# A change to a kernel

A Trainium2 kernel in raw Bass. Each change is traced through the code before it is run; then its result is given, and at the end why.

## The inputs

The reference program's inputs, by name, type and shape:

~~~text
x: float32 [4, 1024, 256]
ctx_2048: float32 [4, 77, 512]
mask_BxS2_ik0: int32 [4, 77]
L0_attn_Wq: float32 [256, 256]
L0_attn_bq: float32 [256]
L0_attn_Wk: float32 [256, 256]
L0_attn_bk: float32 [256]
L0_attn_Wv: float32 [256, 256]
L0_attn_bv: float32 [256]
L0_attn_Wo: float32 [256, 256]
L0_attn_bo: float32 [256]
L0_attn_ln_g: float32 [256]
L0_attn_ln_b: float32 [256]
L0_xattn_b: float32 [1]
L0_ffn_router_w: float32 [256, 8]
L0_ffn_up_w: float32 [8, 256, 1024]
L0_ffn_down_w: float32 [8, 1024, 256]
~~~

## The kernel

This version passes the check below. Parts that the changes do not touch are left out, as marked.

~~~python
from contextlib import ExitStack
import concourse.bass as bass
from concourse import mybir
F32 = mybir.dt.float32
F16 = mybir.dt.float16
BF16 = mybir.dt.bfloat16
I32 = mybir.dt.int32
ALU = mybir.AluOpType
ACT = mybir.ActivationFunctionType
AX_X = mybir.AxisListType.X
SUM = bass.bass_isa.ReduceOp.add
P = 128
B, N, C = 4, 1024, 256
CC = C // P
TB = N // P
NT = B * TB
LH, LD = 16, 16
HPC = P // LD
XH, XD = 8, 32
XPC = P // XD
KEYS = 77
CTX = 2 * C
EXP, TOPK, HID = 8, 4, 1024
HC = HID // P
SLOTS = 256
SB = SLOTS // P
ETILES = (TOPK * B * N + EXP * (SLOTS - 1)) // SLOTS
EBLOCKS = ETILES * SB
PAIRS = HC // 2
TRASH = SB * P
ROWS = B * N + TRASH
FLAT = XH * KEYS
FCH = -(-FLAT // P)
ROW = 2 * C + 2 * EXP
LN_EPS = 1e-5
MASKED = -1e30
XSCALE = 64.0
WTARGET = 2.0 ** 14
HTARGET = 2.0 ** 10
PARTS = 4
LOGIT0 = 1024 - 512 - XPC * KEYS
CONST_STEPS = 18 + 3 * FCH
PIECES = 4
EXPONENT = 0x7F800000
TRANS_SETUP = 4 * CC
# ... lines 46 to 53 stand in the diff
SPAN_MAX = max(b - a for a, b in SPAN)
# ... lines 55 to 68 stand in the diff
TILE_T = numbered(0, [("qkv", i) for i in range(TB)] + [u for u in UNITS if u[0] != "values"])
SMALL = numbered(2 * CC + 2, [u for u in UNITS if u[0] != "logits"])
def layer_kernel(nc, x, ctx, mask, Wq, bq, Wk, bk, Wv, bv, Wo, bo, ln_g, ln_b, xb, router, up, down, out):
    rows = nc.dram_tensor("token_rows", [ROWS, ROW // 2], F32, kind="Internal").ap()
    acc = nc.dram_tensor("token_sums", [ROWS, C], F32, kind="Internal").ap()
    with ExitStack() as all_:
        def keep(name, shape, dt):
            return all_.enter_context(nc.sbuf_tensor(name, shape, dt))
        k = {
            "wu": keep("w_up", [P, EXP, 2, CC, HID], F16),
            "wd": keep("w_down", [P, EXP, 2, HC, C], F16),
            "wpow": keep("w_pow", [P, 2 * EXP], F32),
            "rank": keep("rank", [P, EXP, NT], F32),
            "ident": keep("ident", [P, P], F32),
            "ones": keep("ones", [P, P], F32),
            "nhalf": keep("nhalf", [P, TB], F32),
        }
        attention(nc, k, rows, acc, x, ctx, mask, Wq, bq, Wk, bk, Wv, bv, Wo, bo, ln_g, ln_b, xb, router, up, down)
        with ExitStack() as plan:
            def tab(name, shape, dt):
                return plan.enter_context(nc.sbuf_tensor(name, shape, dt))
            k["slot_row"] = tab("slot_row", [P, EBLOCKS], I32)
            k["tile_expert"] = tab("tile_expert", [P, ETILES], I32)
# ... lines 92 to 98 left out
def attention(nc, k, rows, acc, x, ctx, mask, Wq, bq, Wk, bk, Wv, bv, Wo, bo, ln_g, ln_b, xb, router, up, down):
    st = ExitStack()
    with st:
# ... lines 102 to 109 left out
        Q = sb("Q", [P, TB, C])
        KZ = sb("KZ", [P, TB * (ROW // 2)])
        V = sb("V", [P, TB, CC, P + 1])
        K = KZ[:, 0:TB * C].rearrange("p (t c) -> p t c", c=C)
# ... lines 114 to 125 left out
        vx = sb("vx", [P, FCH, SPAN_MAX, XD + 1])
# ... lines 127 to 130 left out
        pr = sb("pr", [P, 2, XH, KEYS])
# ... lines 132 to 151 left out
        cmpa = sb("cmpa", [P, HT, EXP, EXP], BF16)
        cmpb = sb("cmpb", [P, HT, EXP, EXP], BF16)
# ... lines 154 to 168 left out
        zero32 = K[:, 2, :]
# ... lines 170 to 186 left out
        z_ready, x1_ready = sem("z_ready"), sem("x1_ready")
        lg_ready, xm_ready, xmb_ready, s_ready, p_ready = sem("lg_ready"), sem("xm_ready"), sem("xmb_ready"), sem("s_ready"), sem("p_ready")
        xr8_ready, r2_ready, x2_ready = sem("xr8_ready"), sem("r2_ready"), sem("x2_ready")
# ... lines 190 to 193 left out
        passed = {e: sem(f"passed_{i}") for i, e in enumerate((nc.gpsimd, nc.scalar, nc.vector, nc.sync))}
        x_in = x.rearrange("b (t p) c -> b p t c", p=P)
        rows_out = rows[0:B * N, :].rearrange("(b t p) r -> b p t r", p=P, t=TB)
        acc_out = acc[0:B * N, :].rearrange("(b t p) c -> b p t c", p=P, t=TB)
# ... lines 198 to 204 left out
        def trans_count(b, stage, i):
            return TRANS_SETUP + TRANS_BATCH * b + TRANS[stage, i] + 1
        def small_count(b, stage, i):
            return SMALL_SETUP + SMALL_BATCH * b + SMALL[stage, i] + 1
        block = st.enter_context(nc.Block())
        @block.sync
        def _(sp):
            for w, mat in enumerate((Wq, Wk, Wv, Wo)):
                sp.dma_start(w_nat[:, w, :, :], mat.rearrange("(o p) c -> p o c", p=P)).then_inc(setup_loaded, 16)
            for w, vec in enumerate((bq, bk, bv)):
# ... lines 215 to 219 left out
            sp.dma_start(rw[:, :, :], router.rearrange("(c p) e -> p c e", p=P)).then_inc(setup_loaded2, 16)
# ... lines 221 to 223 left out
            def load_values(of_batch):
                for c, p, h, key, n in SEGMENTS:
                    sp.dma_start(vx[p:p + n, c, h - SPAN[c][0], 0:XD], of_batch[key:key + n, C + h * XD:C + (h + 1) * XD]).then_inc(vx_loaded, 16)
# ... lines 227 to 229 left out
            for j in range(SB):
                sp.dma_start(rows[B * N + j * P:B * N + (j + 1) * P, :], zero16).then_inc(rows_stored[j], 16)
                sp.dma_start(acc[B * N + j * P:B * N + (j + 1) * P, :], zero32).then_inc(acc_stored[j], 16)
            sp.wait_ge(trans_ready, TRANS_SETUP)
            sp.dma_start(X[:, :, :], x_in[0]).then_inc(x_loaded, 16)
            def next_piece(b, q):
                sp.wait_ge(w_split, PARTS * (PIECES * b + (q + 1)))
                lone(sp)
                e, src = 2 * b + (q + 1) // 2, (up_in, down_in)[(q + 1) % 2]
                piece = one(src, e) if not isinstance(e, int) else src[e]
                sp.dma_start(W8[:, :].rearrange("p (c h) -> p c h", c=piece.shape[1]), piece).then_inc(w_loaded, 16)
            def store_x2(b, half):
                sp.wait_ge(x2_ready, TB * b + HT * (half + 1))
                lone(sp)
                at = slice(HT * half, HT * (half + 1))
                dst = acc_out[b] if isinstance(b, int) else one(acc_out, b)
                sp.dma_start(dst[:, at, :], Q[:, at, :]).then_inc(acc_stored[half], 16)
            def store_rows(b, half):
                sp.wait_ge(hi_ready, TB * b + HT * (half + 1))
                lone(sp)
                sp.wait_ge(lo_ready, TB * b + HT * (half + 1))
                lone(sp)
                sp.wait_ge(gates_ready, HALVES * b + half + 1)
                lone(sp)
                at = slice(HT * half, HT * (half + 1))
                dst = rows_out[b] if isinstance(b, int) else one(rows_out, b)
                sp.dma_start(dst[:, at, :], KZ[:, :].rearrange("p (t r) -> p t r", t=TB)[:, at, :]).then_inc(rows_stored[half], 16)
            with sp.Fori(0, B - 1) as b:
                next_piece(b, 0)
                next_piece(b, 1)
                next_piece(b, 2)
                sp.wait_ge(small_free, small_count(b, "proj", TB - 1))
                lone(sp)
                sp.dma_start(X[:, :, :], one(x_in, b + 1)).then_inc(x_loaded, 16)
                sp.dma_start(ctx_sb[:, :], one(ctx, b + 1)[:, 0:C]).then_inc(ctx_loaded, 16)
                sp.wait_ge(mask_ready, b + 1)
                lone(sp)
                sp.dma_start(mint[:, :], mask[bass.ds(b + 1, 1), :]).then_inc(mask_loaded, 16)
                store_x2(b, 0)
                store_rows(b, 0)
                store_x2(b, 1)
                load_values(one(ctx, b + 1))
                next_piece(b, 3)
                store_rows(b, 1)
            next_piece(B - 1, 0)
            next_piece(B - 1, 1)
            store_x2(B - 1, 0)
            store_rows(B - 1, 0)
            next_piece(B - 1, 2)
            store_x2(B - 1, 1)
            store_rows(B - 1, 1)
            for half in range(HALVES):
                sp.wait_ge(acc_stored[half], 16 * (B + 1))
                sp.wait_ge(rows_stored[half], 16 * (B + 1))
        @block.gpsimd
        def _(pool):
            steps = [0]
            def done(ins):
                steps[0] += 1
                ins.then_inc(consts, 1)
                pool.wait_ge(consts, steps[0])
            done(pool.memset(ident[:, :], 0.0))
            done(pool.affine_select(out=ident[:, :], in_=ident[:, :], compare_op=ALU.not_equal, fill=1.0,
                                    base=0, pattern=[[-1, P]], channel_multiplier=1))
            done(pool.memset(ones[:, :], 1.0))
            pool.memset(zero16, 0.0).then_inc(zeros_ready, 1)
            pool.memset(zero32, 0.0).then_inc(zeros_ready, 1)
            done(pool.memset(nhalf[:, :], -0.5))
            done(pool.memset(phalf[:, :], 0.5))
            done(pool.memset(one16[:, :], 1.0))
            done(pool.memset(V[:, :, :, P:P + 1], 1.0))
            done(pool.memset(vx[:, :, :, :], 0.0))
            for c, (h0, h1) in enumerate(SPAN):
                col = vx[:, c, 0:h1 - h0, XD]
                done(pool.memset(col, 1.0))
                done(pool.affine_select(out=col, in_=col, compare_op=ALU.is_ge, fill=0.0, base=c * P - h0 * KEYS,
# ... lines 306 to 308 left out
            for tile, heads, d in ((hsel, XPC, XD), (bsel, HPC, LD)):
# ... lines 310 to 333 left out
                                   at[:, 0, part * n:(part + 1) * n], ALU.subtract).then_inc(w_split, 1)
            def inverse_deviation(b, kind, i):
                pool.wait_ge(mv_ready[kind], TB * b + i + 1)
                lone(pool)
                pool.tensor_scalar(ve[:, kind, i:i + 1], mv[:, kind, i, 1:2], LN_EPS, None, ALU.add).then_inc(ve_ready[kind], 1)
                pool.wait_ge(ve_ready[kind], TB * b + i + 1)
                pool.tensor_tensor(rstd[:, kind, i:i + 1], ve[:, kind, i:i + 1], nhalf[:, 0:1], ALU.pow).then_inc(rstd_ready[kind], 1)
            with pool.Fori(0, B) as b:
                pool.wait_ge(mask_loaded, 16 * b + 16)
                lone(pool)
                pool.tensor_scalar(mrow[:, :], mint[:, :], -1.0, 1.0, ALU.mult, ALU.add).then_inc(pool_step, 1)
                pool.wait_ge(pool_step, 1 + b)
                lone(pool)
                for h in range(XPC):
                    ins = pool.tensor_scalar(mbf[:, h, :], mrow[:, :], MASKED, None, ALU.mult)
                ins.then_inc(mask_ready, 1)
                for i in range(TB):
                    if i == 0:
                        pool.wait_ge(small_free, SMALL_SETUP)
                    pool.wait_ge(trans_ready, trans_count(b, "qkv", i))
                    pool.tensor_tensor(X[:, i, :], X[:, i, :], cvec[:, :], ALU.add).then_inc(xc_ready, 1)
                    if i == FIRST_AT:
                        piece_norm(b, 0)
# ... lines 357 to 368 stand in the diff
                        inverse_deviation(b, 2, i)
                    for q in range(1, PIECES):
                        if step == SQUARE_AT[q]:
                            piece_norm(b, q)
                        if step - SPLIT_AT[q] in (0, 1):
                            for part in range(2):
                                split_low(b, q, 2 * (step - SPLIT_AT[q]) + part)
        @block.scalar
        def _(act):
            for w in range(4):
                for o in range(CC):
                    use = w * CC + o
                    act.wait_ge(trans_ready, use + 1)
                    dst = wqkv[:, :, w * C + o * P:w * C + (o + 1) * P] if w < 3 else woT[:, :, o * P:(o + 1) * P]
                    act.activation(dst, trans[use % 2][:, 0:CC, :], ACT.Copy).then_inc(trans_copied, 1)
            def copy_tile(b, stage, i, scale=1.0):
                act.wait_ge(trans_ready, trans_count(b, stage, i))
                act.activation(tT[:, TILE_T[stage, i] % 2, :, :], trans[TRANS[stage, i] % 2][:, 0:CC, :], ACT.Copy, scale=scale).then_inc(trans_copied, 1)
            def copy_probs(b, part, i):
                act.wait_ge(trans_ready, trans_count(b, part, i))
                rows_, at, n = (P, 0, 4) if part == "values" else (FLAT - 4 * P, 4, 1)
                act.activation(pT[0:rows_, i % 2, at:at + n, :], trans[TRANS[part, i] % 2][0:rows_, 0:n, :], ACT.Copy).then_inc(trans_copied, 1)
            def high_place(b, q):
# ... lines 392 to 400 left out
                    act.wait_ge(wsc_ready, PIECES * b + (q + 1))
                lone(act)
                act.activation(high_place(b, q)[:, at], W8[:, at], ACT.Copy, scale=wsc[:, 0:1])
                act.activation(W8[:, at], W8[:, at], ACT.Copy, scale=wsc[:, 0:1]).then_inc(whi_ready, 1)
            def shares(b, half):
                act.wait_ge(le_shift, HALVES * b + half + 1)
                at = slice(HT * half, HT * (half + 1))
                act.activation(le[:, at, :], le[:, at, :], ACT.Exp).then_inc(le_ready, 1)
            with act.Fori(0, B) as b:
                for i in range(TB + 2):
                    if i < TB:
                        copy_tile(b, "qkv", i)
                    if i >= 2:
                        act.wait_ge(qs_ready, TB * b + i - 1)
                        act.activation(Q[:, i - 2, :], Q[:, i - 2, :], ACT.Exp).then_inc(qe_ready, 1)
                    if i == FIRST_AT:
                        square_sum(b, 0)
                    if i - (FIRST_AT + 3) in range(PARTS):
                        split_high(b, 0, i - (FIRST_AT + 3))
                for g in range(2):
                    if g == 0:
                        act.wait_ge(ks_ready, b + 1)
                    else:
# ... lines 424 to 450 stand in the diff
                        if step - SPLIT_AT[q] in (0, 1):
                            split_high(b, q, 2 * (step - SPLIT_AT[q]) + 1)
                shares(b, 1)
        @block.vector
        def _(dve):
            def small_wait(b, s):
                dve.wait_ge(small_ready, SMALL_SETUP + SMALL_BATCH * b + s + 1)
                return small[(SMALL_SETUP + s) % 2]
            dve.wait_ge(setup_loaded2, 16 * 8)
            dve.wait_ge(consts, CONST_STEPS)
            for c in range(CC):
                dve.tensor_scalar(kdiag[:, c, :], ones[:, :], gb[:, 1, c:c + 1], None, ALU.mult).then_inc(lnbb_ready, 1)
            for c in range(CC):
                dve.wait_ge(small_ready, c + 1)
                dve.tensor_tensor(cvec[:, c * P:(c + 1) * P], small[c][:, 0:P], cvec[:, c * P:(c + 1) * P], ALU.add).then_inc(small_free, 1)
            for c in range(CC):
                dve.tensor_scalar(woT[:, c, :], woT[:, c, :], gb[:, 0, c:c + 1], None, ALU.mult).then_inc(woT_ready, 1)
            def scale(b, q):
                n = PIECES * b + q
                at = k["wpow"][:, bass.ds(n, 1)]
                dve.wait_ge(wnorm_ready, n + 1)
                dve.tensor_scalar(wcl[:, :], wnorm[:, :], 1e-18, None, ALU.max).then_inc(wstep, 1)
                dve.wait_ge(wstep, 3 * n + 1)
# ... lines 474 to 479 left out
            def stats(b, kind, i, src):
                n = TB * b + i
                dve.bn_stats(stat[:, kind, i % 2, :], src).then_inc(stat_ready[kind], 1)
                dve.wait_ge(stat_ready[kind], n + 1)
                lone(dve)
                dve.bn_aggr(mv[:, kind, i, :], stat[:, kind, i % 2, :]).then_inc(mv_ready[kind], 1)
            def norm(b, kind, i, tile, ready):
                dve.wait_ge(rstd_ready[kind], TB * b + i + 1)
                dve.tensor_scalar(tile, tile, mv[:, kind, i, 0:1], rstd[:, kind, i:i + 1], ALU.subtract, ALU.mult).then_inc(ready, 1)
            def take_out(b, i):
                n = TB * b + i
                o = small_wait(b, SMALL["out", i])[:, 0:CC * (P + HPC)].rearrange("p (c m) -> p c m", c=CC)
                rd = rden[:, i % 2, :].rearrange("p (c h) -> p c h", c=CC)
                dve.reciprocal(rd, o[:, :, P:P + HPC]).then_inc(rden_ready, 1)
                dve.wait_ge(rden_ready, n + 1)
                dve.tensor_tensor(K[:, i, :].rearrange("p (c h d) -> p c h d", c=CC, h=HPC),
                                  o[:, :, 0:P].rearrange("p c (h d) -> p c h d", h=HPC),
                                  rd.unsqueeze(3).to_broadcast([P, CC, HPC, LD]), ALU.mult).then_inc(small_free, 1)
                dve.wait_ge(small_free, small_count(b, "out", i))
                stats(b, 0, i, K[:, i, :])
            def take_proj(b, i):
                n = TB * b + i
                y = small_wait(b, SMALL["proj", i])
                dve.wait_ge(xc_ready, n + 1)
                dve.tensor_tensor(V[:, i, :, 0:P], y[:, 0:C].rearrange("p (c d) -> p c d", c=CC),
                                  X[:, i, :].rearrange("p (c d) -> p c d", c=CC), ALU.add).then_inc(small_free, 1)
                dve.wait_ge(small_free, small_count(b, "proj", i))
                stats(b, 1, i, V[:, i, :, 0:P])
            def take_logits(b, i):
                n = TB * b + i
                lg = big[i % 2][:, LOGIT0:LOGIT0 + XH * KEYS].rearrange("p (h k) -> p h k", h=XH)
                dve.wait_ge(lg_ready, n + 1)
                dve.tensor_reduce(xm[:, i % 2, :], lg, AX_X, ALU.max).then_inc(xm_ready, 1)
                dve.wait_ge(xm_ready, n + 1)
                dve.tensor_scalar(xmb[:, i % 2, :], xm[:, i % 2, :], bcol[:, 0:1], None, ALU.add).then_inc(xmb_ready, 1)
                dve.wait_ge(xmb_ready, n + 1)
                dve.scalar_tensor_tensor(out=pr[:, i % 2, :, :], in0=lg, scalar=bcol[:, 0:1],
                                         in1=xmb[:, i % 2, :].unsqueeze(2).to_broadcast([P, XH, KEYS]),
                                         op0=ALU.add, op1=ALU.subtract).then_inc(s_ready, 1)
            def take_values(b, i):
                n = TB * b + i
                o = small_wait(b, SMALL["values", i])[:, 0:XH * (XD + 1)].rearrange("p (h m) -> p h m", h=XH)
                dve.reciprocal(xr8[:, i % 2, :].unsqueeze(2), o[:, :, XD:XD + 1]).then_inc(xr8_ready, 1)
                dve.wait_ge(xr8_ready, n + 1)
                dve.tensor_tensor(Q[:, i, :].rearrange("p (h d) -> p h d", h=XH), o[:, :, 0:XD],
                                  xr8[:, i % 2, :].unsqueeze(2).to_broadcast([P, XH, XD]), ALU.mult).then_inc(small_free, 1)
            def take_router(b, i):
                dve.wait_ge(hi_ready, TB * b + i + 1)
                dve.scalar_tensor_tensor(out=XR[:, i, C:2 * C], in0=Q[:, i, :], scalar=XSCALE, in1=XR[:, i, 0:C],
                                         op0=ALU.mult, op1=ALU.subtract).then_inc(lo_ready, 1)
                lg8 = small_wait(b, SMALL["router", i])
                dve.tensor_copy(L[:, i, :], lg8[:, 0:EXP]).then_inc(small_free, 1)
            def choose(b, half):
                at = slice(HT * half, HT * (half + 1))
                dve.wait_ge(small_free, small_count(b, "router", HT * (half + 1) - 1))
                Lh, lmh = L[:, at, :], lm[:, at]
                lj = Lh.unsqueeze(2).to_broadcast([P, HT, EXP, EXP])
                le_ = Lh.unsqueeze(3).to_broadcast([P, HT, EXP, EXP])
# ... lines 538 to 542 left out
                dve.tensor_tensor(le[:, at, :], Lh, lmh.unsqueeze(2).to_broadcast([P, HT, EXP]), ALU.subtract).then_inc(le_shift, 1)
                dve.wait_ge(route_step, r0 + 3)
                dve.tensor_tensor(cmpb[:, :, :, :], cmpb[:, :, :, :], lower[:, :, :].unsqueeze(1).to_broadcast([P, HT, EXP, EXP]), ALU.mult).then_inc(route_step, 1)
# ... lines 546 to 550 left out
                dve.tensor_copy(k["rank"][:, :, bass.ds(TB * b + HT * half, HT)].rearrange("p e t -> p t e"), rk[:, at, :])
            def gates(b, half):
                at = slice(HT * half, HT * (half + 1))
# ... lines 554 to 562 left out
                dve.tensor_tensor(XR[:, at, 2 * C:ROW].bitcast(F32), le[:, at, :],
                                  gsum[:, 1, at].unsqueeze(2).to_broadcast([P, HT, EXP]), ALU.mult).then_inc(gates_ready, 1)
# ... lines 565 to 567 left out
            with dve.Fori(0, B) as b:
# ... lines 569 to 572 left out
                for i in range(TB):
                    n = TB * b + i
                    if i % HT == 0:
                        dve.wait_ge(rows_stored[i // HT], 16 * (b + 1))
                        dve.wait_ge(acc_stored[i // HT], 16 * (b + 1))
                    src = big[i % 2]
                    dve.wait_ge(qkv_ready, n + 1)
                    dve.tensor_tensor(Q[:, i, :], src[:, 0:C], bias[:, 0:C], ALU.add).then_inc(qk_ready, 1)
                    dve.tensor_tensor(K[:, i, :], src[:, C:2 * C], bias[:, C:2 * C], ALU.add).then_inc(qk_ready, 1)
                    dve.tensor_tensor(V[:, i, :, 0:P], src[:, 2 * C:3 * C].rearrange("p (c d) -> p c d", c=CC),
                                      bias[:, 2 * C:3 * C].rearrange("p (c d) -> p c d", c=CC), ALU.add).then_inc(v_ready, 1)
                    q3 = Q[:, i, :].rearrange("p (h d) -> p h d", h=LH)
                    dve.wait_ge(qk_ready, 2 * n + 2)
                    dve.tensor_reduce(qm[:, i % 2, :], q3, AX_X, ALU.max).then_inc(qm_ready, 1)
                    if i == 0:
                        dve.tensor_copy(kmx[:, :], K[:, 0, :]).then_inc(kmx_ready, 1)
                    else:
                        dve.wait_ge(kmx_ready, n)
                        dve.tensor_tensor(kmx[:, :], kmx[:, :], K[:, i, :], ALU.max).then_inc(kmx_ready, 1)
                    dve.wait_ge(qm_ready, n + 1)
                    dve.tensor_tensor(q3, q3, qm[:, i % 2, :].unsqueeze(2).to_broadcast([P, LH, LD]), ALU.subtract).then_inc(qs_ready, 1)
                    if i == FIRST_AT + 2:
                        scale(b, 0)
                km = small_wait(b, CC)
                dve.tensor_reduce(km2[:, :], km[:, 0:C].rearrange("p (c t) -> p c t", c=CC), AX_X, ALU.max).then_inc(small_free, 1)
                dve.wait_ge(small_free, SMALL_SETUP + SMALL_BATCH * b + CC + 1)
                for c in range(CC):
                    dve.tensor_scalar(kdiag[:, c, :], ident[:, :], km2[:, c:c + 1], None, ALU.mult).then_inc(kdiag_ready, 1)
                kb = small_wait(b, CC + 1)
                for g in range(2):
                    dve.tensor_tensor(K[:, 4 * g:4 * g + 4, :], K[:, 4 * g:4 * g + 4, :],
                                      kb[:, 0:C].unsqueeze(1).to_broadcast([P, 4, C]), ALU.subtract
                                      ).then_inc((ks_ready, small_free)[g], 1)
                for c in range(CC):
                    sp_ = small_wait(b, CC + 2 + c)
                    dve.reciprocal(rst[:, c:c + 1], sp_[:, P:P + 1]).then_inc(rst_ready, 1)
                    dve.wait_ge(rst_ready, CC * b + c + 1)
                    dve.scalar_tensor_tensor(out=state[:, c, 0:P].rearrange("p (h d) -> p h d", h=HPC),
                                             in0=sp_[:, 0:P].rearrange("p (h d) -> p h d", h=HPC), scalar=rst[:, c:c + 1],
# ... lines 612 to 642 stand in the diff
        @block.tensor
        def _(pe):
            pe.wait_ge(consts, CONST_STEPS)
            pe.wait_ge(setup_loaded, 16 * 4)
            for w in range(4):
                for o in range(CC):
                    use = w * CC + o
                    if use >= 2:
                        pe.wait_ge(trans_copied, use - 1)
                    for c in range(CC):
                        ins = pe.transpose(trans[use % 2][:, c, :], w_nat[:, w, o, c * P:(c + 1) * P], ident[:, :])
                    ins.then_inc(trans_ready, 1)
            pe.wait_ge(trans_copied, TRANS_SETUP)
            pe.wait_ge(lnbb_ready, CC)
            for half in range(CC):
                for c in range(CC):
                    ins = pe.matmul(small[half][:, 0:P], kdiag[:, c, :], woT[:, c, half * P:(half + 1) * P],
                                    start=(c == 0), stop=(c == CC - 1))
                ins.then_inc(small_ready, 1)
            with pe.Fori(0, B) as b:
                def turn_tile(stage, i, src):
                    pe.wait_ge(trans_copied, trans_count(b, stage, i) - 2)
                    for c in range(CC):
                        ins = pe.transpose(trans[TRANS[stage, i] % 2][:, c, :], src(c), ident[:, :])
                    ins.then_inc(trans_ready, 1)
                def turned(stage, i):
                    pe.wait_ge(trans_copied, trans_count(b, stage, i))
                    return tT[:, TILE_T[stage, i] % 2, :, :]
# ... lines 671 to 673 left out
                def turn(stage, i):
                    if stage == "out":
                        pe.wait_ge(qe_ready, TB * b + i + 1)
                        turn_tile(stage, i, lambda c: Q[:, i, c * P:(c + 1) * P])
                    elif stage == "proj":
                        pe.wait_ge(z_ready, TB * b + i + 1)
                        turn_tile(stage, i, lambda c: K[:, i, c * P:(c + 1) * P])
                    elif stage == "logits":
                        pe.wait_ge(x1_ready, TB * b + i + 1)
                        turn_tile(stage, i, lambda c: V[:, i, c, 0:P])
                    elif stage == "router":
                        pe.wait_ge(x2_ready, TB * b + i + 1)
                        turn_tile(stage, i, lambda c: Q[:, i, c * P:(c + 1) * P])
                    else:
                        pe.wait_ge(p_ready, TB * b + i + 1)
                        flat = pr[:, i % 2, :, :].rearrange("p h k -> p (h k)")
                        for part, chunks in (("values", range(4)), ("values2", range(4, FCH))):
                            pe.wait_ge(trans_copied, trans_count(b, part, i) - 2)
                            for c in chunks:
                                n = min(P, FLAT - c * P)
                                ins = pe.transpose(trans[TRANS[part, i] % 2][0:n, c % 4, :], flat[:, c * P:c * P + n], ident[:, :])
                            ins.then_inc(trans_ready, 1)
                def multiply(stage, i):
                    if stage == "out":
                        qT = turned(stage, i)
                        if i == 0:
                            pe.wait_ge(small_free, SMALL_SETUP + SMALL_BATCH * b + 2 * CC + 2)
                        dst = small_slot(SMALL[stage, i])
                        for c in range(CC):
                            ins = pe.matmul(dst[:, c * (P + HPC):(c + 1) * (P + HPC)], qT[:, c, :], state[:, c, :], start=True, stop=True)
                        ins.then_inc(small_ready, 1)
                    elif stage == "proj":
                        zT = turned(stage, i)
                        if i == 0:
                            pe.wait_ge(woT_ready, CC)
                        dst = small_slot(SMALL[stage, i])
                        for c in range(CC):
                            ins = pe.matmul(dst[:, 0:C], zT[:, c, :], woT[:, c, :], start=(c == 0), stop=(c == CC - 1))
                        ins.then_inc(small_ready, 1)
                    elif stage == "logits":
                        x1T = turned(stage, i)
                        if i == 0:
                            pe.wait_ge(mask_ready, b + 1)
                        if i >= 2:
                            pe.wait_ge(s_ready, TB * b + i - 1)
                        for c in range(CC):
                            dst = big[i % 2][:, LOGIT0 + c * XPC * KEYS:LOGIT0 + (c + 1) * XPC * KEYS]
                            pe.matmul(dst, x1T[:, c, :], kbd[:, c, :, :].rearrange("p h k -> p (h k)"), start=True, stop=False)
                            ins = pe.matmul(dst, one16[:, :], mbf[:, :, :].rearrange("p h k -> p (h k)"), start=False, stop=True)
                        ins.then_inc(lg_ready, 1)
                    elif stage == "values":
                        if i == 0:
                            pe.wait_ge(vx_loaded, 16 * len(SEGMENTS) * (b + 1))
                        pe.wait_ge(trans_copied, trans_count(b, "values2", i))
                        dst = small_slot(SMALL[stage, i])
                        for c, (h0, h1) in enumerate(SPAN):
                            n = min(P, FLAT - c * P)
                            ins = pe.matmul(dst[:, h0 * (XD + 1):h1 * (XD + 1)], pT[0:n, i % 2, c, :],
                                            vx[0:n, c, 0:h1 - h0, :].rearrange("p h d -> p (h d)"),
                                            start=(c == 0), stop=(c == FCH - 1), skip_group_check=True)
                        ins.then_inc(small_ready, 1)
                    else:
                        x2T = turned(stage, i)
                        dst = small_slot(SMALL[stage, i])
                        for c in range(CC):
                            ins = pe.matmul(dst[:, 0:EXP], x2T[:, c, :], rw[:, c, :], start=(c == 0), stop=(c == CC - 1))
                        ins.then_inc(small_ready, 1)
# ... lines 741 to 747 left out
                    if i >= 1:
                        j = i - 1
                        xT = turned("qkv", j)
                        if j >= 2:
                            pe.wait_ge(v_ready, TB * b + j - 1)
                        for c in range(CC):
                            pe.matmul(big[j % 2][:, 0:2 * C], xT[:, c, :], wqkv[:, c, 0:2 * C], start=(c == 0), stop=(c == CC - 1))
                        for c in range(CC):
                            ins = pe.matmul(big[j % 2][:, 2 * C:3 * C], xT[:, c, :], wqkv[:, c, 2 * C:3 * C], start=(c == 0), stop=(c == CC - 1))
                        ins.then_inc(qkv_ready, 1)
                pe.wait_ge(kmx_ready, TB * b + TB)
                km = small_slot(CC)
                for c in range(CC):
                    ins = pe.transpose(km[:, c * P:(c + 1) * P], kmx[:, c * P:(c + 1) * P], ident[:, :])
                ins.then_inc(small_ready, 1)
                pe.wait_ge(kdiag_ready, CC * b + CC)
                pe.matmul(small_slot(CC + 1)[:, 0:C], ones[:, :], kdiag[:, :, :].rearrange("p c t -> p (c t)"),
                          start=True, stop=True).then_inc(small_ready, 1)
                pe.wait_ge(v_ready, TB * b + TB)
                turn(*UNITS[0])
                for c in range(CC):
                    dst = small_slot(CC + 2 + c)
                    for i in range(TB):
                        if c == 0 and i % 4 == 0:
# ... lines 772 to 783 stand in the diff
        def sb(name, shape, dt=F32):
            return st.enter_context(nc.sbuf_tensor(name, shape, dt))
        def sem(name):
            return st.enter_context(nc.semaphore(name))
        PER = N * B // SLOTS
        HALF = NT // 2
        rank, ones, ident = k["rank"], k["ones"], k["ident"]
        chosen = sb("chosen", [P, EXP, NT])
        before = sb("before", [P, P])
        reset = sb("reset", [P, EXP, NT])
        incl = sb("incl", [P, EXP, NT])
        pos = sb("pos", [P, EXP, NT])
        picked = sb("picked", [P, NT, EXP])
        steps256 = sb("steps256", [P, PER])
        cmpt = sb("cmpt", [P, EXP, PER])
        tiles = sb("tiles", [P, EXP])
        endt = sb("endt", [P, EXP])
        start = sb("start", [P, EXP])
        posk = sb("posk", [P, TOPK, NT])
        posi = sb("posi", [P, TOPK, NT], I32)
        hii = sb("hii", [P, TOPK, NT], I32)
        loi = sb("loi", [P, TOPK, NT], I32)
        hif = sb("hif", [P, TOPK, NT], F16)
        lof = sb("lof", [P, TOPK, NT], F16)
        io = sb("io", [P, EBLOCKS], I32)
        iof = sb("iof", [P, EBLOCKS])
        values = sb("values", [P, EBLOCKS, NT], F16)
# ... lines 811 to 836 left out
        def _(pool):
# ... lines 838 to 854 left out
            done(pool.iota(padi[:, :].rearrange("p (t j) -> p t j", j=SB), pattern=[[0, ETILES], [P, SB]],
                           base=B * N + 1, channel_multiplier=1))
# ... lines 857 to 877 left out
        def _(act):
            act.wait_ge(made, MADE_FIRST)
            act.activation(values[:, :, :], iof[:, :].unsqueeze(2).to_broadcast([P, EBLOCKS, NT]), ACT.Copy).then_inc(values_ready, 1)
        @block.vector
        def _(dve):
# ... lines 883 to 925 left out
            for j in range(TOPK):
# ... lines 927 to 930 left out
                dve.tensor_tensor(lo_is[:, :, :], values[:, 0:P, :], lof[:, j, :].unsqueeze(1).to_broadcast([P, P, NT]),
                                  ALU.is_equal).then_inc(is_ready, 1)
                dve.tensor_tensor(hi_hot[:, j % 2, :, :], values[:, :, :], hif[:, j, :].unsqueeze(1).to_broadcast([P, EBLOCKS, NT]),
# ... lines 934 to 956 left out
def experts(nc, k, rows, acc):
    st = ExitStack()
    with st:
# ... lines 960 to 985 left out
        passed = {e: sem(f"tiles_passed_{i}") for i, e in enumerate((nc.gpsimd, nc.scalar))}
# ... lines 987 to 1036 left out
        def _(pe):
# ... lines 1038 to 1076 left out
            def turn(t, par, half, more=True, prior=(True, True)):
                up_products(t, par, half, expert_of(t))
                if more:
                    row_transposes(t + 1, 1 - par, half + par)
                down_products(t - 1, 1 - par, half, expert_of(t - 1), prior[0])
# ... lines 1082 to 1084 left out
            turn(1, 1, 0, prior=(False, True))
            turn(2, 0, 1, prior=(False, True))
            turn(3, 1, 1)
            with pe.Fori(2, (ETILES - 1) // 2) as u:
                for par in range(2):
                    turn(2 * u + par, par, u)
            last = ETILES - 1
            for t in range(2 * (last // 2), ETILES):
                turn(t, t % 2, t // 2, more=t + 1 < ETILES)
# ... lines 1094 to 1168 left out
def last_norm(nc, k, acc, out):
    st = ExitStack()
    with st:
        def sem(name):
            return st.enter_context(nc.semaphore(name))
        GROUPS = B
# ... lines 1175 to 1183 left out
        a = acc[0:B * N, :].rearrange("(t p) c -> p t c", p=P)
# ... lines 1185 to 1217 left out
_OUTS = [((B, N, C), "float32")]
def kernel(**inputs):
# ... lines 1220 to 1229 left out
    for i, (shape, dtype) in enumerate(_OUTS):
# ... lines 1231 to 1235 left out
~~~

## The check

Each version is built for the chip and then run in the instruction-level simulator with its race detector on. The run must end, and the outputs must be finite and agree with the reference within bounds. A version can fail by a data race, a semaphore race, a deadlock, NaN or inf, wrong values, a read of memory that it has not written, or a refusal by the build. The simulator fills memory that was never written with NaN and refuses most reads of bytes that still belong to an earlier tile. The race detector takes semaphore waits and drains, with what follows from them, as order. Queue order serves between TensorE's matmuls and transposes, except in the row-tile case below; on another engine it does not order a compute instruction's write after an earlier compute instruction's read, whatever the distance. It also counts as data races, when nothing orders them, two engines on one PSUM bank and 32-partition quadrant, reads included; two matmuls from different row tiles of one tiling mode into one bank and quadrant; and two Pool instructions in which different Q7 cores both read or both write the same 16 partitions, the cores being counted from each operand's start partition. A wait on an engine's compute instruction covers its earlier compute instructions. Most reads of SBUF or PSUM bytes last written under another tensor's name are refused, padding included.

## Change 1, to the kernel above

~~~diff
--- before.py
+++ after.py
@@ -46,8 +46,8 @@
 TRANS_BATCH = 7 * TB
 SMALL_SETUP = CC
 SMALL_BATCH = CC + 2 + CC + 4 * TB
-STAGES = ("out", "proj", "logits", "values", "router")
-STEPS = TB + len(STAGES) - 1
+LAG = {"out": 0, "proj": 2, "logits": 4, "values": 5, "router": 7}
+STEPS = TB + LAG["router"]
 HALVES = 2
 HT = TB // HALVES
 SPAN = [(c * P // KEYS, -(-min((c + 1) * P, FLAT) // KEYS)) for c in range(FCH)]
@@ -55,14 +55,17 @@
 SEGMENTS = [(c, max(c * P, h * KEYS) - c * P, h, max(c * P, h * KEYS) - h * KEYS,
              min((c + 1) * P, (h + 1) * KEYS) - max(c * P, h * KEYS))
             for c in range(FCH) for h in range(*SPAN[c])]
-SQUARE_AT = {1: 0, 2: 4, 3: 8}
-SCALE_AT = {1: 1, 2: 5, 3: 9}
-SPLIT_AT = {1: 2, 2: 6, 3: 10}
+SQUARE_AT = {1: 0, 2: 5, 3: 9}
+SCALE_AT = {1: 2, 2: 6, 3: 11}
+SPLIT_AT = {1: 3, 2: 8, 3: 12}
 FIRST_AT = 2
 def pipeline():
-    return [(stage, step - lag) for step in range(STEPS) for lag, stage in enumerate(STAGES) if 0 <= step - lag < TB]
+    return [(stage, step - lag) for step in range(STEPS) for stage, lag in LAG.items() if 0 <= step - lag < TB]
 def numbered(first, names):
     return {name: first + n for n, name in enumerate(names)}
+def tile_of(stage, step):
+    i = step - LAG[stage]
+    return [i] if 0 <= i < TB else []
 UNITS = pipeline()
 TRANS = numbered(0, [("qkv", i) for i in range(TB)]
                  + [(part, i) for stage, i in UNITS for part in ((stage,) if stage != "values" else ("values", "values2"))])
@@ -357,12 +360,11 @@
                 for part in range(PARTS):
                     split_low(b, 0, part)
                 for step in range(STEPS):
-                    if step < TB:
-                        inverse_deviation(b, 0, step)
-                    if 0 <= step - 1 < TB:
-                        inverse_deviation(b, 1, step - 1)
-                    i = step - 3
-                    if 0 <= i < TB:
+                    for i in tile_of("out", step):
+                        inverse_deviation(b, 0, i)
+                    for i in tile_of("proj", step):
+                        inverse_deviation(b, 1, i)
+                    for i in tile_of("values", step):
                         pool.wait_ge(small_free, small_count(b, "values", i))
                         pool.tensor_tensor(Q[:, i, :].rearrange("p (c d) -> p c d", c=CC), Q[:, i, :].rearrange("p (c d) -> p c d", c=CC),
                                            V[:, i, :, 0:P], ALU.add).then_inc(r2_ready, 1)
@@ -424,27 +426,26 @@
                         act.wait_ge(small_free, SMALL_SETUP + SMALL_BATCH * b + CC + 2)
                     act.activation(K[:, g * 4:g * 4 + 4, :], K[:, g * 4:g * 4 + 4, :], ACT.Exp).then_inc(ke_ready, 1)
                 for step in range(STEPS):
-                    if step < TB:
-                        copy_tile(b, "out", step)
-                    if 0 <= step - 1 < TB:
-                        copy_tile(b, "proj", step - 1)
-                    if step == TB:
+                    for i in tile_of("out", step):
+                        copy_tile(b, "out", i)
+                    for i in tile_of("proj", step):
+                        copy_tile(b, "proj", i)
+                    if step == LAG["router"] + HT:
                         shares(b, 0)
                     for q in range(1, PIECES):
                         if step - SPLIT_AT[q] in (0, 1):
                             split_high(b, q, 2 * (step - SPLIT_AT[q]))
-                    if 0 <= step - 2 < TB:
-                        copy_tile(b, "logits", step - 2, XD ** -0.5)
-                    if 0 <= step - 3 < TB:
-                        copy_probs(b, "values", step - 3)
-                        copy_probs(b, "values2", step - 3)
-                    i = step - 4
-                    if 0 <= i < TB:
+                    for i in tile_of("logits", step):
+                        copy_tile(b, "logits", i, XD ** -0.5)
+                    for i in tile_of("values", step):
+                        copy_probs(b, "values", i)
+                        copy_probs(b, "values2", i)
+                    for i in tile_of("router", step):
                         copy_tile(b, "router", i)
                         act.activation(XR[:, i, 0:C], Q[:, i, :], ACT.Copy, scale=XSCALE).then_inc(hi_ready, 1)
-                    if 0 <= step - 2 < TB:
-                        act.wait_ge(s_ready, TB * b + step - 1)
-                        act.activation(pr[:, (step - 2) % 2, :, :], pr[:, (step - 2) % 2, :, :], ACT.Exp).then_inc(p_ready, 1)
+                    for i in tile_of("logits", step):
+                        act.wait_ge(s_ready, TB * b + i + 1)
+                        act.activation(pr[:, i % 2, :, :], pr[:, i % 2, :, :], ACT.Exp).then_inc(p_ready, 1)
                     for q in range(1, PIECES):
                         if step == SQUARE_AT[q]:
                             square_sum(b, q)
@@ -612,31 +613,31 @@
                                              in1=bsel[:, :].unsqueeze(2).to_broadcast([P, HPC, LD]),
                                              op0=ALU.mult, op1=ALU.mult).then_inc(small_free, 1)
                 for step in range(STEPS):
-                    if step < TB:
-                        take_out(b, step)
-                    if 0 <= step - 4 < TB:
-                        norm(b, 2, step - 4, Q[:, step - 4, :], x2_ready)
-                    if 0 <= step - 1 < TB:
-                        take_proj(b, step - 1)
-                    if step < TB:
-                        norm(b, 0, step, K[:, step, :], z_ready)
-                    if 0 <= step - 2 < TB:
-                        take_logits(b, step - 2)
-                    if 0 <= step - 1 < TB:
-                        norm(b, 1, step - 1, V[:, step - 1, :, 0:P], x1_ready)
-                    if 0 <= step - 3 < TB:
-                        take_values(b, step - 3)
-                    if 0 <= step - 4 < TB:
-                        take_router(b, step - 4)
-                    if 0 <= step - 3 < TB:
-                        dve.wait_ge(r2_ready, TB * b + step - 2)
-                        stats(b, 2, step - 3, Q[:, step - 3, :])
+                    for i in tile_of("out", step):
+                        take_out(b, i)
+                    for i in tile_of("values", step - 1):
+                        norm(b, 2, i, Q[:, i, :], x2_ready)
+                    for i in tile_of("proj", step):
+                        take_proj(b, i)
+                    for i in tile_of("out", step):
+                        norm(b, 0, i, K[:, i, :], z_ready)
+                    for i in tile_of("logits", step):
+                        take_logits(b, i)
+                    for i in tile_of("proj", step):
+                        norm(b, 1, i, V[:, i, :, 0:P], x1_ready)
+                    for i in tile_of("values", step):
+                        take_values(b, i)
+                    for i in tile_of("router", step):
+                        take_router(b, i)
+                    for i in tile_of("values", step):
+                        dve.wait_ge(r2_ready, TB * b + i + 1)
+                        stats(b, 2, i, Q[:, i, :])
                     for q in range(1, PIECES):
                         if step == SCALE_AT[q]:
                             scale(b, q)
-                    if step == HT + 3:
+                    if step == LAG["router"] + HT - 1:
                         choose(b, 0)
-                    if step == HT + 4:
+                    if step == LAG["router"] + HT:
                         gates(b, 0)
                 choose(b, 1)
                 gates(b, 1)
@@ -772,12 +773,14 @@
                             pe.wait_ge(ke_ready, 2 * b + i // 4 + 1)
                         ins = pe.matmul(dst[:, 0:P + 1], K[:, i, c * P:(c + 1) * P], V[:, i, c, :], start=(i == 0), stop=(i == TB - 1))
                     ins.then_inc(small_ready, 1)
-                for n in range(1, len(UNITS) - 1):
-                    turn(*UNITS[n])
-                    multiply(*UNITS[n - 1])
-                multiply(*UNITS[-2])
-                turn(*UNITS[-1])
-                multiply(*UNITS[-1])
+                for n in range(1, len(UNITS) + 1):
+                    same = n < len(UNITS) and UNITS[n][0] == UNITS[n - 1][0]
+                    if same:
+                        multiply(*UNITS[n - 1])
+                    if n < len(UNITS):
+                        turn(*UNITS[n])
+                    if not same:
+                        multiply(*UNITS[n - 1])
 def routing(nc, k):
     st = ExitStack()
     with st:
~~~

### Trace

1. Hunks in order.
   - Constants: `STAGES` becomes `LAG` (out 0, proj 2, logits 4, values 5, router 7). `STEPS` goes 12 → 15. `SQUARE_AT` 3: 8 → 9, `SCALE_AT` 3: 9 → 11, `SPLIT_AT` 2: 6 → 8 and 3: 10 → 12, with smaller moves for pieces 1 and 2. `pipeline()` fixes the numbering in `TRANS`, `TILE_T`, `SMALL`.
   - Pool: `inverse_deviation` kinds 0, 1, 2 and the `r2_ready` add move to the new steps.
   - ACT: tile copies, `shares(b, 0)` (step 8 → 11), router copy with `hi_ready`, and the exp of `pr`.
   - DVE: all takes and norms; norm kind 2 at values' step plus 1; `choose` at step 10, `gates` at step 11.
   - PE: the turn/multiply order, with multiply first when two neighbouring units share a stage.
   - The SP block is untouched.

2. Numbering. Step 7 holds out7, proj5, logits3, values2, router0. Step 11 holds logits7, values6, router4. Steps 13 and 14 hold only router6 and router7. ACT copies in the order out, proj, logits, values, values2, router, which equals `TRANS`. DVE frees in the order out, proj, values, router, which equals `SMALL`. There are still 8 units per stage, so `7 * TB` and `4 * TB` stay right.

3. Can PE overwrite `trans` or ACT overwrite `tT` too early? `turn_tile` waits for `trans_count(...) - 2`, the copy two numbers back. In the new loop, turn(n) always follows multiply(n-2), and when the stages match it follows multiply(n-1) too. ACT's `trans_ready` wait therefore covers the matmuls that read the `tT` slot; the Trainium skill's TensorE page has matmuls complete in program order. The same holds for `pT[i % 2]`: turn(values i) follows multiply(values i-2).

4. `pr[i % 2]`: DVE writes tile i after `lg_ready`. multiply(logits i) falls in step i+4, and turn(values i-2) in step i+3, so the read precedes it. `xmb` is covered by `pe.wait_ge(s_ready, TB * b + i - 1)`.

5. `xr8[i % 2]` for values7 at step 12: the reader of slot 1 was values5's multiply at step 10. DVE then waited `r2_ready` for tile 5, which Pool raises after `small_free` of values 5. `stat[:, 2, i % 2]` is covered by norm kind 2's `rstd_ready` wait one step later.

6. `KZ` holds K at 256 words a tile and the rows at 264 words a tile. Row tile i reaches into K tile i+1, last read by turn(proj i+1) in step i+3. The router write comes at step i+7 behind `trans_ready`, so that overlap has more room than before.

7. PE-side cycles at step seams.
   - Step 8 to 9: turn(proj7) needs `z_ready` of 7, DVE step 7.
   - Step 9 to 10: turn(logits6) needs norm kind 1 of tile 6, DVE step 8.
   - Step 11 to 12: turn(values7) precedes multiply(router4) and needs ACT's exp of tile 7. That needs `take_logits(7)`, which DVE runs before `take_router(4)`.
   - Step 12 to 13: turn(router6) needs `x2_ready` of 6, raised at the start of DVE step 12.

   None of these closes a loop.

8. Routing half 0: router3 is at step 10 and `choose(b, 0)` at the end of DVE step 10. `shares(b, 0)` is at ACT step 11 and `gates(b, 0)` at the end of DVE step 11. Between those two engines this is consistent.

9. Weight pieces. `next_piece(b, q)` waits `w_split` of piece q and loads piece q+1 into `W8`. Now split of piece 2 runs in steps 8 and 9, and square of piece 3 is in step 9 as well. Does one step hold both safely? In ACT the q loop reaches q=2 first (`split_high(b, 2, 3)`), then q=3 (`square_sum(b, 3)`). Pool likewise runs `split_low` for q=2 before `piece_norm(b, 3)`. So `w_split` reaches `PARTS * (PIECES * b + 3)` without help from the later calls.

10. Batches 0 to 2: SP runs `next_piece(b, 0)`, `(b, 1)`, `(b, 2)` back to back before anything else. Piece 3 is requested as soon as piece 2 is split, and ACT's step 9 goes on.

11. Last batch, b = 3. SP's order differs: `next_piece(B - 1, 0)`, `next_piece(B - 1, 1)`, `store_x2(B - 1, 0)`, `store_rows(B - 1, 0)`, and only then `next_piece(B - 1, 2)`. Which ACT step must be over before `store_rows(3, 0)` lets go?
   - `store_x2(3, 0)` waits `x2_ready` ≥ 28: norm kind 2 of tile 3 is at DVE step 9, reachable.
   - `store_rows(3, 0)` waits `hi_ready` ≥ 8·3 + 4 = 28. ACT raises it once per router tile, and tile 3 is at step 3 + 7 = 10. After step 9 tiles 0, 1, 2 are done, so `hi_ready` = 27.
   - It also waits `gates_ready` ≥ 7, which needs `shares(3, 0)` in ACT step 11.

12. At the end of ACT step 9 stands `square_sum(3, 3)`, which reads piece 3 from `W8`. Its body is left out; piece 3 is brought in only by the DMA of `next_piece(3, 2)` with `w_loaded`, so the read must wait for that increment. SP has not issued that DMA, since it is held in `store_rows(3, 0)` at `hi_ready` 27 of 28. ACT waits for SP, and SP waits for ACT's step 10.

13. Does the old schedule show the same ring? There `hi_ready` of tile 3 came at ACT step 7 and `shares(b, 0)` early in step 8. `square_sum(b, 3)` was at the end of step 8. DVE's `gates(b, 0)` at the end of step 8 needed nothing after that. SP got through and loaded piece 3 just in time. The change moved the gates by three steps and square 3 by only one, so the order turned round.

14. Could another engine break the ring? Pool at step 9 waits in `piece_norm(3, 3)` for ACT. DVE stops at step 10 in `take_router(3, 3)` on `hi_ready`. PE runs dry behind the copies. No other line loads piece 3 or raises `hi_ready`.

15. Weighing: slots, banks and counters close in steps 2 to 8. The ring of steps 11 and 12 holds on every schedule, in the last batch. The only unseen part is the `w_loaded` wait inside `square_sum`; without it the old read would have raced with the load. The forecast is a hang.

Verdict before the run: it deadlocks (chance of passing: 5 in 100).

### Result

The version deadlocked.

~~~text
DeadlockException: Deadlock detected!
simulate(): machine quiescent with 10 timeline(s) still parked — deadlock:
  Core 0: ACT waits for SP, SP waits for ACT.
  The program has branches, so an instruction said to be still to come may never run.
  Core 0: ACT is stuck at I-1236 (EventSemaphore, just before kernel.py:399): w_loaded (Sem107) is 240 and must be >= 256. SP I-287 (DMACopy, kernel.py:243) would add 16, but comes 5 instructions after I-279, where SP is stuck.
  Core 0: SP is stuck at I-279 (EventSemaphore, just before kernel.py:259): hi_ready (Sem158) is 27 and must be >= 28. ACT I-1151 (Activation, kernel.py:445) adds 1 on each pass of its loop, and ACT is stuck in that loop at I-1236; 7 more instructions would add to it.
  Core 0: DVE is stuck at I-1917 (TensorReduce, kernel.py:513): lg_ready (Sem150) is 30 and must be >= 31. PE I-2428 (Matmult, kernel.py:723) adds 1 on each pass of its loop, and PE is stuck in that loop at I-2739; 7 more instructions would add to it.
  Core 0: PE is stuck at I-2739 (Matmult, kernel.py:695): trans_copied (Sem113) is 219 and must be >= 220. ACT I-881 (Activation, kernel.py:388) adds 1 on each 
~~~

## Trying a fix

Steps 11 and 12 found this ring: ACT I-1236 needs `w_loaded` 256, against 240, while SP I-279 in `store_rows(B - 1, 0)` needs `hi_ready` 28, against 27. The repair must issue `next_piece(B - 1, 2)` before both half-0 stores, as the loop already does.

~~~diff
--- before.py
+++ after.py
@@ -277,7 +277,7 @@
             next_piece(B - 1, 0)
             next_piece(B - 1, 1)
+            next_piece(B - 1, 2)
             store_x2(B - 1, 0)
             store_rows(B - 1, 0)
-            next_piece(B - 1, 2)
             store_x2(B - 1, 1)
             store_rows(B - 1, 1)
~~~

`next_piece(B - 1, 2)` waits only for `w_split` 60, which the splits of piece 2 in steps 8 and 9 supply, so ACT can pass `square_sum` and raise `hi_ready` to 28. No last-batch compute needs the stores, and every count stays the same. The remaining risk is a race in left-out lines or a fault after the attention that the hang hid; the first three batches ran in this SP order, which weighs for a pass. Chance of passing: 90 in 100.

The patched version passed the check.

The run confirms that the attention closes and that no fault stood behind the hang; the patched version was not run on a chip. The patch cures the fault. The forecast's "waits only for `w_split` 60" passes over `lone(sp)`, whose body is left out. The patch gives up storing half 0 ahead of the last request for piece 3. Placing that request between `store_x2(B - 1, 0)` and `store_rows(B - 1, 0)` would also break the ring, so the sentence that the repair must issue it before both half-0 stores asks for too much: it must come only before `store_rows(B - 1, 0)`.

## Why change 1 failed

The deciding rule comes from the code: each queue stops at an unmet wait, so a DMA placed behind one is not issued. Before the change, router tile 3 and `shares(b, 0)` came ahead of piece 3's square, which made the same SP order harmless. The Trainium skill's page on hangs lists unsatisfiable semaphore waits as a cause, so a chip would hang too (not run).

The trace in hindsight. The forecast was right, and steps 11 and 12 decided it. Step 14 is false in "DVE stops at step 10 in `take_router(3, 3)` on `hi_ready`": DVE stops earlier in step 10, in `take_logits` of tile 6, at `lg_ready` 30 of 8·3 + 7 = 31. PE never reaches that multiply, being held in `turn` of values tile 5 at `trans_copied` 219 of 220. Step 12 rested on the left-out body of `square_sum`; the message shows ACT waiting on `w_loaded`, though not the name of the function. Step 14's claim about Pool in `piece_norm` rests on left-out lines and is not settled by the printed message. The pass of the patched version bears out that the place of `next_piece(B - 1, 2)` in SP's queue closed the ring.

To carry over. When a change shifts pipeline lags, compare for each engine pair the step that produces what a DMA queue waits for with the step that consumes what the queue issues afterwards, and do so separately for a peeled last iteration whose queue order differs from the loop's.
